# A change to a kernel

A Trainium2 kernel in raw Bass. Each change is traced through the code before it is run; then its result is given, and at the end why.

## The inputs

From the reference program:

~~~python
kernel_name = 'mk_perceiver_d2_seqx_r4_f9fba0'
~~~

The reference program's inputs, by name, type and shape:

~~~text
x: float32 [1, 256, 512]
ctx_2048: float32 [1, 4096, 512]
L0_xattn_Wq: float32 [512, 2048]
L0_xattn_Wk: float32 [512, 2048]
L0_xattn_Wv: float32 [512, 2048]
L0_xattn_Wo: float32 [2048, 512]
L0_attn_W_qkv: float32 [512, 1536]
L0_attn_W_out: float32 [512, 512]
L0_attn_b_out: float32 [512]
L0_ffn_W_up: float32 [512, 512]
L0_ffn_W_down: float32 [512, 512]
L0_ffn_W_gate: float32 [8, 512]
L0_ffn_W_expert: float32 [512, 512]
L1_xattn_W_qkv: float32 [1536, 512]
L1_xattn_W_o: float32 [512, 512]
L1_xattn_beta_q: float32 []
L1_xattn_beta_k: float32 []
L1_xattn_gate: float32 []
L1_xattn_log_tau: float32 []
L1_attn_W_qkv: float32 [512, 1536]
L1_attn_b_qkv: float32 [1536]
L1_attn_W_proj: float32 [512, 512]
L1_attn_b_proj: float32 [512]
L1_ffn_router_w: float32 [64, 512]
L1_ffn_w1: float32 [64, 192, 512]
L1_ffn_v1: float32 [64, 192, 512]
L1_ffn_w2: float32 [64, 192, 512]
~~~

## The kernel

This version passes the check below. Parts that the changes do not touch are left out, as marked.

~~~python
from contextlib import ExitStack
import numpy as np
import concourse.bass as bass
from concourse import mybir
F32 = mybir.dt.float32
F32R = mybir.dt.float32r
BF16 = mybir.dt.bfloat16
U32 = mybir.dt.uint32
ALU = mybir.AluOpType
ACT = mybir.ActivationFunctionType
AX = mybir.AxisListType
P = 128
T, D = 256, 512
TT, DT = T // P, D // P
NKV = 4096
KVT = NKV // P
CH = 512
NCH = NKV // CH
CT = CH // P
XH, XHD = 16, 128
SH, SHD = 16, 32
# ... lines 22 to 32 left out
def matmuls(e, dst, terms):
    for n, (lhs, rhs) in enumerate(terms):
        last = e.matmul(dst, lhs, rhs, start=(n == 0), stop=(n == len(terms) - 1))
    return last
def three_pass(pairs):
    return [t for (lh, ll), (rh, rl) in pairs for t in ((lh, rh), (ll, rh), (lh, rl))]
# ... lines 39 to 46 left out
def build(nc, a, out):
    ctx = ExitStack()
    with ctx:
        def sems(names):
            return [ctx.enter_context(nc.semaphore(n)) for n in names.split()]
# ... lines 52 to 67 left out
        vareps = sb("vareps", [P, TT])
        rstd = sb("rstd", [P, TT])
        small = sb("small", [P, 8])
        flags = sb("flags", [P, 8], mybir.dt.int32)
        banks = [ctx.enter_context(nc.psum_tensor(f"bank{i}", [P, 512], F32)) for i in range(6)]
        twin = ctx.enter_context(nc.psum_tensor("bank67", [P, 1024], F32))
        consts_set, = sems("consts_set")
        ln_var, ln_rstd, ln_xn, ln_turned, ln_xT, vector_step = sems("ln_var ln_rstd ln_xn ln_turned ln_xT vector_step")
        own = Steps(vector_step)
        IDENT_SET, ATT_SET, LOW_ONES, MASKS_SET, SLOTS_COUNTED, SLOTS_SET, H_ZEROED = 4, (8, 9), 10, 12, 15, 17, 18
        def gpsimd_constants(e):
            e.memset(ident[:], 0.0).then_inc(consts_set, 1)
            e.memset(ones_col[:], 1.0).then_inc(consts_set, 1)
            e.memset(half[:], -0.5).then_inc(consts_set, 1)
# ... lines 82 to 88 stand in the diff
            for i in range(TT):
# ... lines 90 to 95 stand in the diff
                                ALU.subtract, ALU.mult).then_inc(ln_xn, 1)
        def gpsimd_norm(e, n):
            if n == 0:
                e.wait_ge(consts_set, 3)
            e.wait_ge(ln_var, n + 1)
            e.tensor_tensor(rstd[:], vareps[:], half[:], ALU.pow).then_inc(ln_rstd, 1)
        def tensor_norm(e, n, xn):
            for i in range(TT):
                e.wait_ge(ln_xn, TT * n + i + 1)
                for c in range(DT):
                    t = e.transpose(banks[i][:, c * P:(c + 1) * P], xn[:, i, c * P:(c + 1) * P], ident[:])
                t.then_inc(ln_turned, 1)
        def scalar_norm(e, n):
            for i in range(TT):
                e.wait_ge(ln_turned, TT * n + i + 1)
                e.copy(xT[:, :, i * P:(i + 1) * P], banks[i][:].rearrange("p (c t) -> p c t", c=4)).then_inc(ln_xT, 1)
        cT_hi, cT_lo = place(0, ("cT_hi", [P, NCH, DT, CH], F32R), ("cT_lo", [P, NCH, DT, CH], F32R))
        (S, wqo_raw, wk_raw, wv_raw, wk_hi, wk_lo, wv_hi, wv_lo, q_hi, q_lo, k_hi, k_lo, v_hi, v_lo, vT,
         mx, esum, mrow, mxr, oT, esum_t, e_hi, e_lo) = place(
            WORK, ("S", [P, KVT, T], F32),
            ("wqo_raw", [P, D], F32), ("wk_raw", [P, DT, P], F32), ("wv_raw", [P, DT, P], F32),
            ("wk_hi", [P, DT, P], F32R), ("wk_lo", [P, DT, P], F32R), ("wv_hi", [P, DT, P], F32R), ("wv_lo", [P, DT, P], F32R),
            ("q_hi", [P, T], F32R), ("q_lo", [P, T], F32R), ("k_hi", [P, CH], F32R), ("k_lo", [P, CH], F32R),
            ("v_hi", [P, CH], F32R), ("v_lo", [P, CH], F32R), ("vT", [P, CH], F32),
            ("mx", [P, CT, T], F32), ("esum", [P, CT, T], F32), ("mrow", [P, T], F32), ("mxr", [P, T], F32),
            ("oT", [P, T], F32), ("esum_t", [P, T], F32),
            ("e_hi", [P, 2, CT, T], F32R), ("e_lo", [P, 2, CT, T], F32R))
        LANDING = WORK + 4 * (KVT * T + 7 * DT * P + 2 * T + 5 * CH + 2 * CT * T + 4 * T)
        ctx_raw = place(LANDING, *[(f"ctx_raw{i}", [P, DT, CH], F32) for i in range(2)])
        ctx_raw += place(WORK + 2 * KVT * T, *[(f"ctx_raw{i}", [P, DT, CH], F32) for i in (2, 3)])
        xn0 = mx[:].rearrange("p a t -> p (a t)").rearrange("p (i d) -> p i d", i=TT)
# ... lines 127 to 132 stand in the diff
            "q_projected q_rounded q_split k_projected k_rounded k_split")
        scored, s_stored, max_folded, max_ready, shifted, raised, e_rounded, e_split, e_summed = sems(
            "scored s_stored max_folded max_ready shifted raised e_rounded e_split e_summed")
        v_projected, v_moved, v_turned, v_rounded, v_split, weighed = sems(
            "v_projected v_moved v_turned v_rounded v_split weighed")
        o_moved, sum_folded, sum_ready, sum_inverted, y_projected, x_added = sems(
            "o_moved sum_folded sum_ready sum_inverted y_projected x_added")
        K_BANK, V_BANK, O_BANK, VT_BANK, Q_BANK, Y_BANKS = 0, 1, 2, 3, 4, (5, 4)
        qo_order = [("wq", 0), ("wq", 1), ("wq", 2)]
        for h in range(XH):
# ... lines 143 to 148 stand in the diff
            return (v_hi, v_lo, V_BANK) if n < NCH and n % 2 else (k_hi, k_lo, K_BANK)
        def v_place(n):
            return (k_hi, k_lo, K_BANK) if n >= NH - NCH and n % 2 else (v_hi, v_lo, V_BANK)
        def k_before(n):
            return n - 1 if 2 <= n <= NCH else n if n > NCH else 0
        def sync_cross(e):
            def load_qo(n):
                which, h = qo_order[n]
                e.dma_start(wq_raw if which == "wq" else wqo_raw[:], a[which][h]).then_inc(wqo_in, 16)
            def load_ctx(j):
                b, _ = landing[j]
                e.dma_start(ctx_raw[b][:], a["ctxT"][:, :, chunk(j)]).then_inc(ctx_in[b], 16)
            def load_wk(h):
                if h < XH:
                    if h:
                        e.wait_ge(wk_split, h)
                    e.dma_start(wk_raw[:], a["wk"][h]).then_inc(wk_in, 16)
            def load_wv(h):
                if h < XH:
# ... lines 168 to 192 stand in the diff
                    e.wait_ge(y_projected, h)
                    if loads < len(qo_order):
                        load_qo(loads)
                        loads += 1
                if h + 2 < XH:
                    e.wait_ge(q_projected, h + 3)
                    load_qo(loads)
                    loads += 1
                    load_wk(h + 3)
                if h < XH - 1:
                    load_wv(h + 2)
        def tensor_cross(e):
            def project_q(h):
                e.wait_ge(wqo_in, qo_value["wq", h])
                if h == 0:
                    e.wait_ge(ln_xT, TT)
                else:
                    e.wait_ge(q_split, h)
                if h >= 3:
                    e.wait_ge(x_added, TT * (h - 2))
                matmuls(e, banks[Q_BANK][:, 0:T], [(wq_raw[:, c, :], xT[:, c, :]) for c in range(DT)]).then_inc(q_projected, 1)
            def project_k(h, j):
# ... lines 215 to 230 stand in the diff
                e.wait_ge(k_split, n + 1)
                if j == 0:
                    e.wait_ge(q_split, h + 1)
                if n:
                    e.wait_ge(s_stored, n)
                for i in range(CT):
                    kk = slice(i * P, (i + 1) * P)
                    t = matmuls(e, twin[:, i * T:(i + 1) * T], three_pass([((hi[:, kk], lo[:, kk]), (q_hi[:], q_lo[:]))]))
                t.then_inc(scored, 1)
            def project_v(h, j):
                n = h * NCH + j
                _, _, b = v_place(n)
                if j == 0:
                    e.wait_ge(wv_split, h + 1)
                if n == 0:
                    e.wait_ge(k_split, NCH)
                elif n == NH - NCH + 1:
                    e.wait_ge(k_split, NH)
                else:
                    e.wait_ge(v_moved, n if n <= NH - NCH else n - 1)
                matmuls(e, banks[b][:], three_pass([
                    ((wv_hi[:, c, :], wv_lo[:, c, :]), (cT_hi[:, j, c, :], cT_lo[:, j, c, :])) for c in range(DT)
                ])).then_inc(v_projected, 1)
            def turn_v(h, j):
                n = h * NCH + j
                e.wait_ge(v_moved, n + 1)
                if n:
                    e.wait_ge(v_split, n)
                for i in range(CT):
                    t = e.transpose(banks[VT_BANK][:, i * P:(i + 1) * P], vT[:, i * P:(i + 1) * P], ident[:])
                t.then_inc(v_turned, 1)
            def weigh(h, j):
                n = h * NCH + j
                hi, lo, _ = v_place(n)
                e.wait_ge(v_split, n + 1)
                e.wait_ge(e_split, n + 1)
                if j == 0 and h:
                    e.wait_ge(sum_inverted, h)
                for i in range(CT):
                    kk = slice(i * P, (i + 1) * P)
                    for m, (l, r) in enumerate(((hi, e_hi), (lo, e_hi), (hi, e_lo))):
                        t = e.matmul(banks[O_BANK][:, 0:T], l[:, kk], r[:, j % 2, i, :],
                                     start=(j == 0 and i == 0 and m == 0), stop=(j == NCH - 1 and i == CT - 1 and m == 2))
                t.then_inc(weighed, 1)
            def finish_head(h):
                e.wait_ge(sum_folded, h + 1)
                e.wait_ge(o_moved, h + 1)
                for i in range(TT):
                    t = e.matmul(banks[O_BANK][:, T + i:T + i + 1], esum_t[:, i * P:(i + 1) * P], ones_col[:], start=True, stop=True)
                t.then_inc(sum_ready, 1)
                e.wait_ge(wqo_in, qo_value["wo", h])
                if h:
                    e.wait_ge(x_added, TT * h)
                e.wait_ge(q_split, min(h + 3, XH))
# ... lines 285 to 329 stand in the diff
                e.wait_ge(wk_in, 16 * (h + 1))
                if h:
                    e.wait_ge(k_projected, NCH * h)
                e.copy(wk_hi[:], wk_raw[:]).then_inc(wk_rounded, 1)
            def round_wv(h):
                e.wait_ge(wv_in, 16 * (h + 1))
                if h:
                    e.wait_ge(v_projected, NCH * h)
                e.copy(wv_hi[:], wv_raw[:]).then_inc(wv_rounded, 1)
            def round_q(h):
                e.wait_ge(q_projected, h + 1)
                if h:
                    e.wait_ge(scored, NCH * h)
# ... lines 343 to 350 stand in the diff
                e.wait_ge(k_projected, n + 1)
                if k_before(n):
                    e.wait_ge(scored, k_before(n))
                e.copy(hi[:], banks[b][:]).then_inc(k_rounded, 1)
            def store_scores(h, j):
                n = h * NCH + j
                e.wait_ge(scored, n + 1)
                if h:
# ... lines 359 to 365 stand in the diff
                Sj = S[:, j * CT:(j + 1) * CT, :]
                e.wait_ge(shifted, n + 1)
                e.activation(Sj, Sj, ACT.Exp).then_inc(raised, 1)
                if n >= 2:
                    e.wait_ge(weighed, n - 1)
                e.wait_ge(raised, n + 1)
                e.copy(e_hi[:, j % 2], Sj).then_inc(e_rounded, 1)
            def move_v(h, j):
                n = h * NCH + j
                _, _, b = v_place(n)
                e.wait_ge(v_projected, n + 1)
                if n:
                    e.wait_ge(v_turned, n)
                e.copy(vT[:], banks[b][:]).then_inc(v_moved, 1)
            def round_v(h, j):
                n = h * NCH + j
                hi, _, _ = v_place(n)
                e.wait_ge(v_turned, n + 1)
                if n == 0 or n == NH - NCH + 1:
                    e.wait_ge(scored, NCH if n == 0 else NH)
                else:
                    e.wait_ge(weighed, n if n <= NH - NCH else n - 1)
                e.copy(hi[:], banks[VT_BANK][:]).then_inc(v_rounded, 1)
            def move_o(h):
                e.wait_ge(weighed, NCH * (h + 1))
                if h:
                    e.wait_ge(y_projected, h)
# ... lines 393 to 411 stand in the diff
                    round_k(h + 1, j)
                    if j == NCH - 1 and h + 2 < XH:
                        round_wk(h + 2)
                    if j == 0 and h > 0:
                        move_o(h - 1)
                        move_v(h, j)
                    exponentials(h, j)
                    if j > 0 or h == 0:
                        move_v(h, j)
                    if j == NCH - 1:
                        round_wv(h + 1)
                    round_v(h, j)
                    store_scores(h + 1, j)
                if h + 2 < XH:
# ... lines 426 to 436 stand in the diff
                e.wait_ge(wk_rounded, h + 1)
                e.tensor_tensor(wk_lo[:], wk_raw[:], wk_hi[:].bitcast(F32), ALU.subtract).then_inc(wk_split, 1)
            def split_wv(h):
                e.wait_ge(wv_rounded, h + 1)
                e.tensor_tensor(wv_lo[:], wv_raw[:], wv_hi[:].bitcast(F32), ALU.subtract).then_inc(wv_split, 1)
            def split_q(h):
                e.wait_ge(q_rounded, h + 1)
                e.scalar_tensor_tensor(q_lo[:], banks[Q_BANK][:, 0:T], Q_SCALE, q_hi[:].bitcast(F32),
# ... lines 445 to 453 stand in the diff
                e.wait_ge(k_rounded, n + 1)
                e.tensor_tensor(lo[:], banks[b][:], hi[:].bitcast(F32), ALU.subtract).then_inc(k_split, 1)
            def keep_max(h, j):
                n = h * NCH + j
                Sj = S[:, j * CT:(j + 1) * CT, :]
                e.wait_ge(s_stored, n + 1)
                if j == 0:
                    if h == 0:
                        e.wait_ge(ln_turned, TT)
                    else:
                        e.wait_ge(max_folded, h)
                    own.done(e.tensor_copy(mx[:], Sj))
                else:
                    own.wait(e)
# ... lines 468 to 473 left out
            def shift(h, j):
                n = h * NCH + j
                Sj = S[:, j * CT:(j + 1) * CT, :]
                if j == 0:
                    e.wait_ge(max_ready, h + 1)
                e.tensor_tensor(Sj, Sj, mrow[:].unsqueeze(1).to_broadcast([P, CT, T]), ALU.subtract).then_inc(shifted, 1)
            def split_e(h, j):
                n = h * NCH + j
                e.wait_ge(e_rounded, n + 1)
                e.tensor_tensor(e_lo[:, j % 2], S[:, j * CT:(j + 1) * CT, :], e_hi[:, j % 2].bitcast(F32),
                                ALU.subtract).then_inc(e_split, 1)
# ... lines 485 to 494 left out
            def split_v(h, j):
                n = h * NCH + j
                hi, lo, _ = v_place(n)
                e.wait_ge(v_rounded, n + 1)
                e.tensor_tensor(lo[:], banks[VT_BANK][:], hi[:].bitcast(F32), ALU.subtract).then_inc(v_split, 1)
            def fold_sum(h):
                e.wait_ge(e_summed, NCH * (h + 1))
                if h:
                    e.wait_ge(sum_ready, h)
                e.tensor_reduce(esum_t[:], esum[:].rearrange("p a t -> p t a"), AX.X, ALU.add).then_inc(sum_folded, 1)
            def invert_sum(h):
                e.wait_ge(sum_ready, h + 1)
                if h:
                    e.wait_ge(x_added, TT * h)
                e.reciprocal(small[:, 0:TT], banks[O_BANK][:, T:T + TT]).then_inc(sum_inverted, 1)
            def add_head(h):
                e.wait_ge(y_projected, h + 1)
                e.wait_ge(sum_inverted, h + 1)
# ... lines 513 to 534 stand in the diff
                    if j:
                        shift(h, j)
                    split_k(h + 1, j)
                    if j == NCH - 1 and h + 2 < XH:
                        split_wk(h + 2)
# ... lines 540 to 569 stand in the diff
            add_head(h)
        def gpsimd_cross(e):
            for h in range(XH):
                e.wait_ge(max_folded, h + 1)
                if h:
                    e.wait_ge(shifted, NCH * h)
                e.partition_all_reduce(mrow[:], mxr[:], P, bass.bass_isa.ReduceOp.max).then_inc(max_ready, 1)
        CROSS_DONE = TT * XH
        SHG = P // SHD
        RING = 2 * SHG
        def att_memory(tag):
            return place(
                WORK, (f"{tag}w_qkv", [P, 3, DT, D], F32), (f"{tag}w_out", [P, DT, D], F32), (f"{tag}b_out", [P, D], F32),
                (f"{tag}b_qk", [P, 8], F32), (f"{tag}b_v", [P, D], F32), (f"{tag}xn", [P, TT, D], F32),
# ... lines 584 to 591 left out
        att_w_in = sems("att_wq_in att_wk_in att_wv_in")
        att_wout_in, att_b_in = sems("att_wout_in att_b_in")
        ATT_B, ATT_W = (16, 64), (16, 48)
        qk_projected, qk_moved, av_projected, av_moved = sems("qk_projected qk_moved av_projected av_moved")
        mag_found, mag_max, quant_scaled, quant_mag, quant_val, quant_done = sems(
            "mag_found mag_max quant_scaled quant_mag quant_val quant_done")
        as_done, as_max, as_negs, as_turned, as_moved, as_doneT, as_raised, as_weighed, ao_moved = sems(
            "as_done as_max as_negs as_turned as_moved as_doneT as_raised as_weighed ao_moved")
        att_out, att_added = sems("att_out att_added")
# ... lines 601 to 605 left out
        def head_rows(r):
            return slice(SHD * r, SHD * (r + 1))
# ... lines 608 to 635 left out
        def tensor_attention(e, k):
            w, w_out, _, _, _, xn, qkT, v, q8, k8, v8, eT, _, _, _, _ = att_mem[k]
            qs, ks, vs = (q8, k8, v8) if k == 0 else (qkT[:, 0:4, :], qkT[:, 4:8, :], v)
            base = SH * k
            def scores(f, heads):
                if heads[0]:
                    e.wait_ge(as_max, base + SHG * f + 1)
                elif f:
# ... lines 644 to 656 left out
            def scores_turned(f):
# ... lines 658 to 660 left out
                for kt in range(TT):
# ... lines 662 to 665 left out
                    for r in range(SHG):
                        three = slice(SHD * r, SHD * r + 3)
                        t = e.matmul(turned_bank(r)[:, kt * T:(kt + 1) * T], ones_bf[three, :], negsT[three, f % 2, :],
# ... lines 669 to 688 left out
            tensor_norm(e, n_norm, xn)
            e.wait_ge(ln_xT, TT * (n_norm + 1))
# ... lines 691 to 722 left out
        def att_mags(k):
            xn, eT = att_mem[k][5], att_mem[k][11]
            return eT[:, RING - 2:RING, :].rearrange("p a b -> p (a b)"), xn[:].rearrange("p i d -> p (i d)")
        def scalar_attention(e, k):
            _, _, _, b_qk, _, _, qkT, v, _, _, _, eT, _, _, _, sc = att_mem[k]
# ... lines 728 to 737 left out
            def move_qk(f):
                e.wait_ge(qk_projected, 4 * k + f // 2 + 1)
                if k == 0:
                    t = e.copy(qkT[:, f - 1:f + 1, :].rearrange("p a t -> p (a t)"), banks[f // 2][:])
# ... lines 742 to 745 left out
            def move_maxima(f):
# ... lines 747 to 749 left out
                e.copy(negsT[:, f % 2, :], turned_bank(0)[:, 0:T]).then_inc(as_moved, 1)
# ... lines 751 to 769 left out
            if k == 0:
                scale_to_e4m3(1)
                for i in range(TT):
                    e.wait_ge(av_projected, i + 1)
                    e.copy(v[:, i, :], banks[4 + i][:]).then_inc(av_moved, 1)
# ... lines 775 to 780 left out
        def vector_attention(e, k):
            _, _, b_out, _, b_v, xn, qkT, v, q8, k8, v8, _, inv, mx, rest, sc = att_mem[k]
# ... lines 783 to 796 left out
            def round_to_e4m3(n, o):
# ... lines 798 to 806 left out
                e.scalar_tensor_tensor(o, m, 1.5 * 2.0 ** 14, t, ALU.max, ALU.subtract).then_inc(quant_done, 1)
# ... lines 808 to 813 left out
            def split_maxima(f):
# ... lines 815 to 820 left out
                own.done(e.scalar_tensor_tensor(rest[:], mx[:, f % 2], -1.0, parts[:, :, :, 0], ALU.mult, ALU.subtract))
# ... lines 822 to 824 left out
                e.tensor_tensor(parts[:, :, :, 2], rest[:], parts[:, :, :, 1], ALU.subtract).then_inc(as_negs, 1)
# ... lines 826 to 835 left out
            vector_norm(e, 1 if k == 0 else 4, xn)
# ... lines 837 to 883 left out
        w_up, w_down, w_exp, _, hT, xn3, g3 = place(
# ... lines 885 to 887 left out
        landed = {"w_up": (wk_in, 16 * XH + 16), "w_down": (wv_in, 16 * XH + 16), "w_exp": (wqo_in, 16 * len(qo_order) + 16),
                  "w_gate": (x_in, 32), "w_q4": (att_w_in[0], 32), "w_o4": (att_w_in[1], 32), "scalars": (att_w_in[2], 32),
                  "router": (x_in, 48)}
        up_ready, up_moved, gate_ready, gate_best, gate_neg, gate_raised = sems(
            "up_ready up_moved gate_ready gate_best gate_neg gate_raised")
        exp_ready, exp_added, down_ready, ffn_added = sems("exp_ready exp_added down_ready ffn_added")
        def sync_ffn(e):
# ... lines 895 to 898 left out
            e.dma_start(w_gate[:], a["w_gate"]).then_inc(x_in, 16)
        def tensor_ffn(e):
            tensor_norm(e, 2, xn3)
            e.wait_ge(ln_xT, TT * 3)
# ... lines 903 to 908 left out
            for i in range(TT):
                tok = slice(i * P, (i + 1) * P)
# ... lines 911 to 936 left out
        def vector_ffn(e):
            e.wait_ge(att_added, TT)
            vector_norm(e, 2, xn3)
# ... lines 940 to 947 left out
                own.wait(e)
                own.done(e.tensor_scalar(g3[:, o + 14:o + 16], g3[:, o + 10:o + 12], g3[:, o + 13:o + 14], None, ALU.mult))
                own.wait(e)
                own.done(e.tensor_reduce(g3[:, o + 16:o + 17], g3[:, o + 14:o + 16], AX.X, ALU.add))
                e.wait_ge(exp_ready, i + 1)
                own.wait(e)
                e.scalar_tensor_tensor(x[:, i, :], banks[3][:], g3[:, o + 16:o + 17], x[:, i, :], ALU.mult, ALU.add).then_inc(exp_added, 1)
                e.wait_ge(down_ready, i + 1)
                e.wait_ge(exp_added, i + 1)
                e.tensor_tensor(x[:, i, :], banks[4][:], x[:, i, :], ALU.add).then_inc(ffn_added, 1)
        S1, ex4, cand, w_o4, qT_hi, qT_lo, sc4, w_q4, xn4, av = place(
            WORK, ("S1", [P, TT, NKV], F32), ("ex4", [P, NKV], F32), ("cand", [P, TT, CH], F32), ("w_o4", [P, DT, D], F32),
            ("qT_hi", [P, DT, T], F32R), ("qT_lo", [P, DT, T], F32R), ("sc4", [P, 64], F32),
            ("w_q4", [P, DT, D], F32), ("xn4", [P, TT, D], F32), ("av", [P, TT, D], F32))
# ... lines 962 to 968 stand in the diff
        over_found, over_all, threshold_set, full_done0, full_done1 = sems(
            "over_found over_all threshold_set full_done0 full_done1")
        full_done = (full_done0, full_done1)
        p_raised, p_kept, p_inverted, p_turns, p_moved = sems("p_raised p_kept p_inverted p_turns p_moved")
        m_weighed, av_ready, av_turned, av_back, m_out, mem_added = sems("m_weighed av_ready av_turned av_back m_out mem_added")
        BLK = 64
        BPC = CH // BLK
        ROUNDS = -(-CLIP // 8)
        LAST = (CLIP - 1) % 8
        QUARTERS = 4
        CPQ = NCH // QUARTERS
        sums4 = sc4[:, 48:48 + TT * QUARTERS].rearrange("p (i n) -> p i n", i=TT)
        def col4(lo, hi=None):
            return sc4[:, lo:(hi or lo + 1)]
        def best(i, lo, hi=None):
            return sc4[:, 16 + 16 * i + lo:16 + 16 * i + (hi or lo + 1)]
        def strided(n):
            first = n // BPC * CH + n % BPC
            return slice(first, n // BPC * CH + CH, BPC)
        def quarter(n):
            return slice(n * NKV // QUARTERS, (n + 1) * NKV // QUARTERS)
# ... lines 990 to 993 left out
        def sync_memory(e):
# ... lines 995 to 998 left out
            for j in range(NCH):
                e.wait_ge(m_scored, NCH + j + 1)
                e.dma_start(ctx_nat[:, CT * j:CT * (j + 1), :], a["ctx"][:, CT * j:CT * (j + 1), :]).then_inc(ctx_in[j // 2], 16)
        def tensor_memory(e):
            def score_tile(i):
                tok = slice(i * P, (i + 1) * P)
                for j in range(NCH):
# ... lines 1006 to 1008 left out
                    matmuls(e, banks[score4_bank(n)][:], three_pass([
                        ((qT_hi[:, c, tok], qT_lo[:, c, tok]), (cT_hi[:, j, c, :], cT_lo[:, j, c, :])) for c in range(DT)
# ... lines 1011 to 1019 left out
            def weigh_chunk(i, n):
                e.wait_ge(p_moved, i * NCH + n + 1)
                if i == 0 and n % 2 == 0:
                    e.wait_ge(ctx_in[n // 2], NAT_IN[n // 2])
# ... lines 1024 to 1039 left out
            e.wait_ge(ln_xT, TT * 4)
# ... lines 1041 to 1060 left out
        def scalar_memory(e):
            def store(i, j):
# ... lines 1063 to 1066 left out
                e.activation(S1[:, i, chunk(j)], banks[score4_bank(n)][:], ACT.Copy, scale=col4(12)).then_inc(m_stored, 1)
# ... lines 1068 to 1073 left out
            def move_back(i, n):
# ... lines 1075 to 1078 left out
                e.copy(pT[:, CT * n:CT * (n + 1), i * P:(i + 1) * P],
                       banks[s % 2][:].rearrange("p (c t) -> p c t", c=CT)).then_inc(p_moved, 1)
            def av_tile(i):
                e.wait_ge(av_turned, i + 1)
                e.copy(xT[:, :, i * P:(i + 1) * P], av_bank(i).rearrange("p (c t) -> p c t", c=DT)).then_inc(av_back, 1)
# ... lines 1084 to 1087 left out
            for f in range(1, DT, 2):
                e.wait_ge(q4_projected, f // 2 + 1)
                e.copy(qT_hi[:, f - 1:f + 1, :].rearrange("p a t -> p (a t)"), banks[f // 2][:]).then_inc(q4_rounded, 1)
# ... lines 1091 to 1105 left out
        def vector_memory(e):
# ... lines 1107 to 1164 left out
            vector_norm(e, 3, xn4)
# ... lines 1166 to 1180 left out
            for f in range(1, DT, 2):
                e.wait_ge(q4_rounded, f // 2 + 1)
                e.tensor_tensor(qT_lo[:, f - 1:f + 1, :].rearrange("p a t -> p (a t)"), banks[f // 2][:],
                                qT_hi[:, f - 1:f + 1, :].rearrange("p a t -> p (a t)").bitcast(F32), ALU.subtract).then_inc(q4_split, 1)
# ... lines 1185 to 1212 left out
        moe_in = sems(" ".join(f"moe_in{n}" for n in range(N_RING)))
        slots_out, slots_in, y_out = sems("slots_out slots_in y_out")
        xn_rounded, xn_split, routed, logits_moved, route_best, route_raised, route_masked = sems(
            "xn_rounded xn_split routed logits_moved route_best route_raised route_masked")
        ranked, slot_made, slot_turned, slot_moved, route_gate = sems("ranked slot_made slot_turned slot_moved route_gate")
        sel_made, gathered, xg_moved, gates_found, gates_moved = sems("sel_made gathered xg_moved gates_found gates_moved")
        hid_up, hid_silu, hid_made, hid_turned, hid_moved, hid_down = sems("hid_up hid_silu hid_made hid_turned hid_moved hid_down")
        y_rounded, y_split, selT_made, spread, y_added = sems("y_rounded y_split selT_made spread y_added")
# ... lines 1221 to 1224 left out
        halves = (slice(0, P // 2), slice(P // 2, P))
# ... lines 1226 to 1229 left out
        def gpsimd_slots(e):
# ... lines 1231 to 1236 left out
            for n, rows in enumerate(halves):
# ... lines 1238 to 1243 left out
        def sync_moe_weights(e):
# ... lines 1245 to 1248 left out
            e.dma_start(w_router[:], a["router"]).then_inc(x_in, 16)
        def sync_moe(e):
# ... lines 1251 to 1253 left out
            for s, rows in enumerate(halves):
# ... lines 1255 to 1262 left out
        def tensor_moe(e):
            def gather(g, c):
# ... lines 1265 to 1270 left out
                cols = slice(c * P, (c + 1) * P)
                matmuls(e, gather_bank(g, c), [(xn[:, i, cols], sel[:, g % 2, i, :]) for i in range(TT) for xn in (xn_hi, xn_lo)]).then_inc(gathered, 1)
            def find_gates(g):
# ... lines 1274 to 1278 left out
                for n in range(GROUP):
                    pair = slice(n * P, (n + 1) * P)
                    two = slice(EPP * (GROUP * g + n), EPP * (GROUP * g + n + 1))
# ... lines 1282 to 1284 left out
            def up(p):
# ... lines 1286 to 1289 left out
                for c in range(DT):
# ... lines 1291 to 1294 left out
                    for s, rows in enumerate(halves):
# ... lines 1296 to 1308 left out
            def down(p):
# ... lines 1310 to 1313 left out
                for s, rows in enumerate(halves):
# ... lines 1315 to 1325 left out
            e.wait_ge(ln_xT, TT * 6)
# ... lines 1327 to 1355 left out
        def scalar_moe(e):
            def move_xg(g, c):
# ... lines 1358 to 1360 left out
                e.copy(xg[:, g % 2, c, :], gather_bank(g, c)).then_inc(xg_moved, 1)
            def round_y(p):
# ... lines 1363 to 1365 left out
                e.copy(y_hi[:, p % 2, :], banks[Y_BANK[p % 2]][:]).then_inc(y_rounded, 1)
            scalar_norm(e, 5)
            e.wait_ge(routed, TT)
            e.copy(logit[:].rearrange("p i n -> p (i n)"), banks[2][:, 0:TT * E]).then_inc(logits_moved, 1)
# ... lines 1370 to 1373 left out
            e.copy(xn_hi[:], xn6[:]).then_inc(xn_rounded, 1)
# ... lines 1375 to 1387 left out
        def vector_moe(e):
            def make_sel(g):
# ... lines 1390 to 1392 left out
                experts = slice(EPP * GROUP * g, EPP * GROUP * (g + 1))
# ... lines 1394 to 1397 left out
            def move_gates(g):
# ... lines 1399 to 1401 left out
                for s, rows in enumerate(halves):
# ... lines 1403 to 1410 left out
            def make_hid(p):
# ... lines 1412 to 1422 left out
                for s, rows in enumerate(halves):
# ... lines 1424 to 1430 left out
            def split_y(p):
# ... lines 1432 to 1434 left out
                e.tensor_tensor(y_lo[:, p % 2, :], banks[Y_BANK[p % 2]][:], y_hi[:, p % 2, :].bitcast(F32), ALU.subtract).then_inc(y_split, 1)
            e.wait_ge(att_added, 2 * TT)
            vector_norm(e, 5, xn6)
# ... lines 1438 to 1454 left out
            e.tensor_tensor(xn_lo[:], xn6[:], xn_hi[:].bitcast(F32), ALU.subtract).then_inc(xn_split, 1)
# ... lines 1456 to 1485 left out
        def _(e):
# ... lines 1487 to 1493 left out
        def _(e):
# ... lines 1495 to 1501 left out
        def _(e):
# ... lines 1503 to 1509 left out
        def _(e):
# ... lines 1511 to 1524 left out
        def _(e):
# ... lines 1526 to 1534 left out
def kernel(**inputs):
# ... lines 1536 to 1544 left out
    laid = {
        "x": i["x"][0].reshape(TT, P, D).transpose(1, 0, 2),
        "ctxT": width_tiles(ctx.T), "ctx": ctx.reshape(KVT, P, D).transpose(1, 0, 2),
# ... lines 1548 to 1569 left out
~~~

## The check

Each version is built for the chip and then run in the instruction-level simulator with its race detector on. The run must end, and the outputs must be finite and agree with the reference within bounds. A version can fail by a data race, a semaphore race, a deadlock, NaN or inf, wrong values, a read of memory that it has not written, or a refusal by the build. The simulator fills memory that was never written with NaN and refuses most reads of bytes that still belong to an earlier tile.

## Change 1, to the kernel above

~~~diff
--- before.py
+++ after.py
@@ -82,7 +82,7 @@
             e.wait_ge(consts_set, 1)
             e.affine_select(out=ident[:], in_=ident[:], compare_op=ALU.not_equal, fill=1.0, base=0,
                             pattern=[[-1, P]], channel_multiplier=1).then_inc(consts_set, 1)
-        def vector_norm(e, n, xn):
+        def vector_norm(e, n, xn, meanwhile=None):
             for i in range(TT):
                 own.done(e.bn_stats(stats[:, i, :], x[:, i, :]))
             own.wait(e)
@@ -90,6 +90,8 @@
                 own.done(e.bn_aggr(meanvar[:, i, :], stats[:, i, :]))
             own.wait(e)
             e.tensor_scalar(vareps[:], meanvar[:, :, 1], EPS, None, ALU.add).then_inc(ln_var, 1)
+            if meanwhile:
+                meanwhile()
             e.wait_ge(ln_rstd, n + 1)
             for i in range(TT):
                 e.tensor_scalar(xn[:, i, :], x[:, i, :], meanvar[:, i, 0:1], rstd[:, i:i + 1],
@@ -127,6 +129,7 @@
         wq_raw = wqo_raw[:].rearrange("p (c m) -> p c m", c=DT)
         x_in, wqo_in, wk_in, wv_in = sems("x_in wqo_in wk_in wv_in")
         ctx_in = sems("ctx_in0 ctx_in1 ctx_in2 ctx_in3")
+        half_in, = sems("half_in")
         wk_rounded, wk_split, wv_rounded, wv_split, ctx_rounded, ctx_split = sems(
             "wk_rounded wk_split wv_rounded wv_split ctx_rounded ctx_split")
         q_projected, q_rounded, q_split, k_projected, k_rounded, k_split = sems(
@@ -143,6 +146,7 @@
             qo_order += [("wo", h)] + ([("wq", h + 3)] if h + 3 < XH else [])
         qo_value = {which: 16 * (n + 1) for n, which in enumerate(qo_order)}
         landing = {0: (0, 16), 1: (1, 16), 2: (2, 16), 3: (3, 16), 4: (0, 32), 5: (1, 32), 6: (0, 48), 7: (1, 48)}
+        CTX_HALVES = (slice(0, DT // 2), slice(DT // 2, DT))
         def chunk(j):
             return slice(j * CH, (j + 1) * CH)
         def k_place(n):
@@ -168,25 +172,26 @@
                     if h:
                         e.wait_ge(wv_split, h)
                     e.dma_start(wv_raw[:], a["wv"][h]).then_inc(wv_in, 16)
+            e.dma_start(x[:], a["x"]).then_inc(x_in, 16)
             load_wk(0)
-            load_ctx(0)
-            e.dma_start(x[:], a["x"]).then_inc(x_in, 16)
+            for cs, landed_half in zip(CTX_HALVES, (half_in, ctx_in[0])):
+                e.dma_start(ctx_raw[0][:, cs, :], a["ctxT"][:, cs, chunk(0)]).then_inc(landed_half, 16)
             load_qo(0)
             for j in range(1, 4):
                 load_ctx(j)
+            load_wk(1)
             load_wv(0)
-            load_wk(1)
-            e.wait_ge(ctx_split, 1)
+            e.wait_ge(ctx_split, 2)
             load_ctx(4)
             e.wait_ge(q_projected, 1)
             load_qo(1)
             for j in (5, 6, 7):
-                e.wait_ge(ctx_split, j - 3 if j == 5 else j - 1)
+                e.wait_ge(ctx_split, j - 2 if j == 5 else j)
                 load_ctx(j)
+            load_wv(1)
+            load_wk(2)
             e.wait_ge(q_projected, 2)
             load_qo(2)
-            load_wv(1)
-            load_wk(2)
             loads = 3
             for h in range(XH):
                 if h > 0:
@@ -215,16 +220,16 @@
                 n = h * NCH + j
                 if j == 0:
                     e.wait_ge(wk_split, h + 1)
-                if h == 0:
-                    e.wait_ge(ctx_split, j + 1)
-                    if j == 1:
-                        e.wait_ge(ln_xT, TT)
                 if k_before(n):
                     e.wait_ge(k_split, k_before(n))
                 _, _, b = k_place(n)
-                matmuls(e, banks[b][:], three_pass([
-                    ((wk_hi[:, c, :], wk_lo[:, c, :]), (cT_hi[:, j, c, :], cT_lo[:, j, c, :])) for c in range(DT)
-                ])).then_inc(k_projected, 1)
+                for c in range(DT):
+                    if h == 0 and (j > 0 and c == 0 or j == 0 and c % 2 == 0):
+                        e.wait_ge(ctx_split, j + 2 if j else c // 2 + 1)
+                    three = three_pass([((wk_hi[:, c, :], wk_lo[:, c, :]), (cT_hi[:, j, c, :], cT_lo[:, j, c, :]))])
+                    for m, (l, r) in enumerate(three):
+                        t = e.matmul(banks[b][:], l, r, start=(c == 0 and m == 0), stop=(c == DT - 1 and m == 2))
+                t.then_inc(k_projected, 1)
             def scores(h, j):
                 n = h * NCH + j
                 hi, lo, _ = k_place(n)
@@ -285,45 +290,47 @@
                 for i in range(TT):
                     t = e.matmul(banks[Y_BANKS[i]][:], oT[:, i * P:(i + 1) * P], wqo_raw[:], start=True, stop=True)
                 t.then_inc(y_projected, 1)
-            project_k(0, 0)
             e.wait_ge(consts_set, IDENT_SET)
-            e.wait_ge(k_rounded, 1)
-            e.wait_ge(k_split, 1)
             tensor_norm(e, 0, xn0)
             project_q(0)
+            project_k(0, 0)
             for j in range(NCH):
                 if j + 1 < NCH:
                     project_k(0, j + 1)
+                else:
+                    project_q(1)
                 scores(0, j)
-            project_q(1)
             for h in range(XH - 1):
                 for j in range(NCH):
                     project_k(h + 1, j)
-                    if j == 0 and h > 0:
-                        weigh(h - 1, NCH - 1)
+                    if j == 0:
+                        if h > 0:
+                            weigh(h - 1, NCH - 1)
                         project_v(h, j)
-                        finish_head(h - 1)
                     elif j == 1:
                         project_v(h, j)
                         weigh(h, j - 1)
                     else:
-                        if j > 0:
-                            weigh(h, j - 1)
+                        weigh(h, j - 1)
                         project_v(h, j)
                     scores(h + 1, j)
                     turn_v(h, j)
+                    if j == 0 and h > 0:
+                        finish_head(h - 1)
                     if j == NCH // 2 and h + 2 < XH:
                         project_q(h + 2)
             h = XH - 1
+            project_v(h, 0)
+            weigh(h - 1, NCH - 1)
+            turn_v(h, 0)
+            project_v(h, 1)
+            finish_head(h - 1)
             for j in range(NCH):
-                project_v(h, j)
-                if j:
-                    weigh(h, j - 1)
-                else:
-                    weigh(h - 1, NCH - 1)
-                    finish_head(h - 1)
-                turn_v(h, j)
-            weigh(h, NCH - 1)
+                if j + 2 < NCH:
+                    project_v(h, j + 2)
+                if j + 1 < NCH:
+                    turn_v(h, j + 1)
+                weigh(h, j)
             finish_head(h)
         def scalar_cross(e):
             def round_wk(h):
@@ -343,8 +350,12 @@
                 e.activation(q_hi[:], banks[Q_BANK][:, 0:T], ACT.Copy, scale=Q_SCALE).then_inc(q_rounded, 1)
             def round_ctx(j):
                 b, value = landing[j]
-                e.wait_ge(ctx_in[b], value)
-                e.copy(cT_hi[:, j], ctx_raw[b][:]).then_inc(ctx_rounded, 1)
+                for n, cs in enumerate(CTX_HALVES if j == 0 else (slice(0, DT),)):
+                    if j == 0 and n == 0:
+                        e.wait_ge(half_in, 16)
+                    else:
+                        e.wait_ge(ctx_in[b], value)
+                    e.copy(cT_hi[:, j, cs], ctx_raw[b][:, cs]).then_inc(ctx_rounded, 1)
             def round_k(h, j):
                 n = h * NCH + j
                 hi, _, b = k_place(n)
@@ -359,7 +370,7 @@
                     e.wait_ge(e_split, n - NCH + 1)
                     e.wait_ge(e_summed, n - NCH + 1)
                 elif j == NCH // 2:
-                    e.wait_ge(ctx_split, 4)
+                    e.wait_ge(ctx_split, 5)
                 e.copy(S[:, j * CT:(j + 1) * CT, :].rearrange("p a t -> p (a t)"), twin[:]).then_inc(s_stored, 1)
             def exponentials(h, j):
                 n = h * NCH + j
@@ -393,19 +404,21 @@
                 e.copy(oT[:], banks[O_BANK][:, 0:T]).then_inc(o_moved, 1)
             round_wk(0)
             round_ctx(0)
+            scalar_norm(e, 0)
+            round_ctx(1)
+            round_q(0)
             round_k(0, 0)
-            scalar_norm(e, 0)
-            round_q(0)
-            round_ctx(1)
             round_ctx(2)
             for j in range(NCH):
                 if j + 1 < NCH:
                     round_k(0, j + 1)
+                if j + 1 == NCH - 1:
+                    round_wk(1)
                 if j + 3 < NCH:
                     round_ctx(j + 3)
+                elif j + 3 == NCH:
+                    round_wv(0)
                 store_scores(0, j)
-            round_wv(0)
-            round_wk(1)
             round_q(1)
             for h in range(XH - 1):
                 for j in range(NCH):
@@ -426,11 +439,13 @@
                     round_q(h + 2)
             h = XH - 1
             for j in range(NCH):
-                move_v(h, j)
                 if j == 0:
+                    move_v(h, 0)
                     move_o(h - 1)
                 exponentials(h, j)
                 round_v(h, j)
+                if j + 1 < NCH:
+                    move_v(h, j + 1)
             move_o(h)
         def vector_cross(e):
             def split_wk(h):
@@ -445,9 +460,10 @@
                                        ALU.mult, ALU.subtract).then_inc(q_split, 1)
             def split_ctx(j):
                 b, _ = landing[j]
-                e.wait_ge(ctx_rounded, j + 1)
-                e.tensor_tensor(cT_lo[:, j], ctx_raw[b][:], cT_hi[:, j].bitcast(F32),
-                                ALU.subtract).then_inc(ctx_split, 1)
+                for n, cs in enumerate(CTX_HALVES if j == 0 else (slice(0, DT),)):
+                    e.wait_ge(ctx_rounded, j + 2 if j else n + 1)
+                    e.tensor_tensor(cT_lo[:, j, cs], ctx_raw[b][:, cs], cT_hi[:, j, cs].bitcast(F32),
+                                    ALU.subtract).then_inc(ctx_split, 1)
             def split_k(h, j):
                 n = h * NCH + j
                 hi, lo, b = k_place(n)
@@ -513,22 +529,23 @@
                 for i in range(TT):
                     e.scalar_tensor_tensor(x[:, i, :], banks[Y_BANKS[i]][:], small[:, i:i + 1], x[:, i, :],
                                            ALU.mult, ALU.add).then_inc(x_added, 1)
-            split_wk(0)
+            e.wait_ge(x_in, 16)
+            vector_norm(e, 0, xn0, lambda: split_wk(0))
             split_ctx(0)
+            split_ctx(1)
+            split_q(0)
             split_k(0, 0)
-            e.wait_ge(x_in, 16)
-            vector_norm(e, 0, xn0)
-            split_q(0)
-            split_ctx(1)
             split_ctx(2)
             for j in range(NCH):
                 if j + 1 < NCH:
                     split_k(0, j + 1)
+                if j + 1 == NCH - 1:
+                    split_wk(1)
                 if j + 3 < NCH:
                     split_ctx(j + 3)
+                elif j + 3 == NCH:
+                    split_wv(0)
                 keep_max(0, j)
-            split_wv(0)
-            split_wk(1)
             split_q(1)
             for h in range(XH - 1):
                 for j in range(NCH):
@@ -540,30 +557,31 @@
                     if j == 0:
                         if h > 0:
                             fold_sum(h - 1)
-                            invert_sum(h - 1)
                         shift(h, j)
+                    if j == 1 and h > 0:
+                        add_head(h - 1)
                     split_e(h, j)
                     sum_e(h, j)
-                    if j == 0 and h > 0:
-                        add_head(h - 1)
                     if j == NCH - 1:
                         split_wv(h + 1)
                     split_v(h, j)
                     keep_max(h + 1, j)
+                    if j == 0 and h > 0:
+                        invert_sum(h - 1)
                 if h + 2 < XH:
                     split_q(h + 2)
             h = XH - 1
+            fold_sum(h - 1)
+            shift(h, 0)
+            shift(h, 1)
             for j in range(NCH):
+                split_e(h, j)
+                split_v(h, j)
                 if j == 0:
-                    fold_sum(h - 1)
                     invert_sum(h - 1)
-                    shift(h, 0)
-                if j + 1 < NCH:
-                    shift(h, j + 1)
-                split_e(h, j)
-                if j == 0:
                     add_head(h - 1)
-                split_v(h, j)
+                if j + 2 < NCH:
+                    shift(h, j + 2)
                 sum_e(h, j)
             fold_sum(h)
             invert_sum(h)
@@ -962,7 +980,7 @@
         whole, = place(WORK + 4 * (TT * NKV + NKV + TT * CH + DT * D + 2 * DT * T + 64), ("whole", [P, NKV], F32))
         ctx_nat, = place(0, ("ctx_nat", [P, KVT, D], F32))
         pT, = place(64 * KB, ("pT", [P, KVT, T], F32))
-        NAT_IN = [16 * sum(b == n for b, _ in landing.values()) + 32 for n in range(4)]
+        NAT_IN = [max(value for b, value in landing.values() if b == n) + 32 for n in range(4)]
         coef_raised, coef_ready, q4_projected, q4_rounded, q4_split = sems(
             "coef_raised coef_ready q4_projected q4_rounded q4_split")
         m_scored, m_stored, m_kept, best_max = sems("m_scored m_stored m_kept best_max")
~~~

### Trace

1. Diff in order.
- `vector_norm` gains `meanwhile`, called after the `ln_var` increment.
- New semaphore `half_in`; new `CTX_HALVES` splits the DT axis into 0:2 and 2:4.
- Sync: x is loaded first and chunk 0 in two DMAs; `ctx_split` thresholds shift; `load_wk(1)`, `load_wv(1)`, `load_wk(2)` move.
- `project_k`: per-c waits and explicit start/stop; the `ln_xT` wait is gone.
- Tensor prelude, head loop and last head are reordered (banks 0, 1, 2, 3, 4, 5).
- Scalar and vector: `round_ctx`/`split_ctx` in halves; prelude, loop and last head reordered.
- `store_scores` threshold goes 4 to 5; `NAT_IN` is rewritten.

2. Do the chunk 0 halves land before they are read? The first DMA posts `half_in` 16, the second `ctx_in[0]` 16. `round_ctx(0)` waits `half_in` 16 for c 0:2, then `ctx_in[0]` 16 for c 2:4. One DMA per semaphore, so neither wait can be filled by a mixture, the hazard the Trainium skill's DMA page describes for two transfers in flight on one semaphore. Chunk 4 posts to `ctx_in[0]` only after `ctx_split` 2, which needs both halves. Closed.

3. Counts. `ctx_rounded` and `ctx_split` reach 2 after chunk 0 and j+2 after chunk j, 9 in all. `split_ctx` waits 1, 2, then j+2. Buffer reuse:
- `load_ctx(4)` waits 2 (chunk 0 split).
- `load_ctx(5)` waits 3 (chunk 1 split).
- `load_ctx(6)` waits 6 (chunk 4 split).
- `load_ctx(7)` waits 7 (chunk 5 split).
S chunks 4 to 7 lie over ctx_raw2/3; `store_scores(0,4)` waits 5, meaning chunks 0 to 3 are split. `NAT_IN` is max 48, 48, 16, 16 plus 32, that is 80, 80, 48, 48, equal to the old sums. Any use of these counts in left-out lines cannot be checked.

4. `project_k`. For h=0, j=0 it waits 1 at c=0 and 2 at c=2; for j=7 it waits 9 at c=0. Start is on the first of 12 matmuls and stop on c=3, m=2. The term order is that of `three_pass`. The group is unbroken in its bank.

5. Does dropping the bank 0/1 waits race with the norm? `tensor_norm` transposes into banks 0 and 1 and `scalar_norm` reads them. `project_q(0)` waits `ln_xT` 2, and `project_k(0,0)` (bank 0) and `project_k(0,1)` (bank 1) follow on the tensor queue. Both reads are complete by then. Nobody used bank 0 before the norm now, so the removed `k_rounded`/`k_split` waits guard nothing.

6. Prelude progress. Vector: waits x, statistics, `split_wk(0)` waiting `wk_rounded` 1, which scalar posts first. Then xn, the transposes, `scalar_norm` (scalar has already rounded both halves), `split_ctx(0)`, `split_ctx(1)` fed by scalar's `round_ctx(1)`, then q and k. Scalar `round_q(0)` needs `q_projected` 1 and `round_k(0,0)` needs `ctx_split` 2; both precede it. `meanwhile` touches none of vareps, meanvar or rstd. x is waited for before `bn_stats`. `keep_max(0,0)` overwrites xn0 only after `ln_turned` 2. No cycle.

7. Weight moves. At j=5 scalar `round_wv(0)` needs `wv_in` 16; sync's `load_wk(1)` before it needs only `wk_split` 1. At j=6 `round_wk(1)` waits `k_projected` 8; tensor issues `project_k(0,7)` in that trip before `scores(0,6)`. `split_wk(1)` waits `wk_rounded` 2. Sync's `load_wv(1)` waits `wv_split` 1 and `load_wk(2)` waits `wk_split` 2; all ctx loads were issued earlier, so j=5 and j=6 are reachable. `project_q(1)` before `scores(0,7)` needs `q_split` 1 and wq1, loaded after `q_projected` 1. It writes bank 4 after `q_split` 1, and `round_q(1)` still waits `scored` 8 before replacing q_hi.

8. Head loop, h=1, j=0. Tensor: `project_k(2,0)`, `weigh(0,7)`, `project_v(1,0)`, `scores(2,0)`, `turn_v(1,0)`, `finish_head(0)`. Vector: `split_k`, `fold_sum(0)`, `shift`, `split_e`, `sum_e`, `split_v`, `keep_max(2,0)`, `invert_sum(0)`. Does `keep_max` or `invert_sum` block tensor? `turn_v(1,0)` needs `v_moved` 9, posted before `exponentials(1,0)`, and `v_split` 8. `finish_head(0)` needs `sum_folded` 1 and `o_moved` 1, both posted earlier. `sum_ready` follows, then `sum_inverted` 1. Tensor's `weigh(1,0)` in trip j=1 waits `sum_inverted` 1 before clearing bank 2, and `finish_head` waits `o_moved`, so the bank 2 accesses are ordered.

9. `add_head(0)` at j=1 follows `split_k(2,1)`, which tensor feeds after `finish_head(0)`. It needs `y_projected` 1. wo0 is loaded after `q_projected` 3, from h=0 j=4; `q_split` 3 comes at the end of h=0. Bank 4 is rewritten by `project_q(3)` only after `x_added` 2. `small` is rewritten by `invert_sum(1)` after `x_added` 2. `oT` is rewritten after `y_projected`. Ordered.

10. Last head, n=120 to 127. Tensor: `project_v` 120 waits `v_moved` 120; `weigh` 119; `turn_v` 120 waits `v_moved` 121; `project_v` 121 (bank 0) waits `k_split` 128; `finish_head(14)`. Loop j=0: `project_v` 122 (bank 1) waits `v_moved` 121, so 120 has left bank 1; `turn_v` 121 waits `v_moved` 122 and `v_split` 121; `weigh` 120. Scalar: `move_v` 120, `move_o(14)`, exp 120, `round_v` 120, `move_v` 121 after `v_turned` 121, so vT is free. A middle trip: `round_v` 122 waits `weighed` 121 and `v_turned` 123; tensor supplies them in trips 0 and 1. At j=7 only `weigh` 127 remains.

11. Vector in that head: `shift` of 120 and 121 is done before the loop, so exp 120 and 121 can run. `invert_sum(14)` waits `sum_ready` 15, which needs `o_moved` 15 and `sum_folded` 15, both supplied without later vector work. `add_head(14)` needs wo14, loaded after `y_projected` 14, and `q_split` 16, long met. `shift(15,2)` follows; j+2 reaches 7 at j=5. `fold_sum(14)` precedes `sum_e(15,0)`; the body of `sum_e` is left out, but that relative order is kept.

12. Forecast: counts, buffer reuse and bank hand-overs all close. The riskiest new access is `project_k(0,0)` writing bank 0 straight after the norm, closed by `e.wait_ge(ln_xT, TT)` in `project_q(0)`. The next is `finish_head` behind `scores` and `turn_v`, closed by `o_moved` and `sum_inverted`. The version should pass.

Verdict before the run: it passes the check (chance of passing: 88 in 100).

### Result

The version passed the check. It also gave the right result on a Trainium2 chip.

## Why change 1 passed

A near version failed with a semaphore race:

~~~text
SemaphoreRace: Activation (I-13283) waits for semaphore $111 ctx_in0 >= 16, which can be met by SP (I-16379) (incremented it to 16) and also by SP (I-16380) (incremented it to 32): on hardware the wait may pass after either.
~~~

From that version to this one:

~~~diff
--- before.py
+++ after.py
@@ -130,4 +130,5 @@
         x_in, wqo_in, wk_in, wv_in = sems("x_in wqo_in wk_in wv_in")
         ctx_in = sems("ctx_in0 ctx_in1 ctx_in2 ctx_in3")
+        half_in, = sems("half_in")
         wk_rounded, wk_split, wv_rounded, wv_split, ctx_rounded, ctx_split = sems(
             "wk_rounded wk_split wv_rounded wv_split ctx_rounded ctx_split")
@@ -145,5 +146,5 @@
             qo_order += [("wo", h)] + ([("wq", h + 3)] if h + 3 < XH else [])
         qo_value = {which: 16 * (n + 1) for n, which in enumerate(qo_order)}
-        landing = {0: (0, 32), 1: (1, 16), 2: (2, 16), 3: (3, 16), 4: (0, 48), 5: (1, 32), 6: (0, 64), 7: (1, 48)}
+        landing = {0: (0, 16), 1: (1, 16), 2: (2, 16), 3: (3, 16), 4: (0, 32), 5: (1, 32), 6: (0, 48), 7: (1, 48)}
         CTX_HALVES = (slice(0, DT // 2), slice(DT // 2, DT))
         def chunk(j):
@@ -174,6 +175,6 @@
             e.dma_start(x[:], a["x"]).then_inc(x_in, 16)
             load_wk(0)
-            for cs in CTX_HALVES:
-                e.dma_start(ctx_raw[0][:, cs, :], a["ctxT"][:, cs, chunk(0)]).then_inc(ctx_in[0], 16)
+            for cs, landed_half in zip(CTX_HALVES, (half_in, ctx_in[0])):
+                e.dma_start(ctx_raw[0][:, cs, :], a["ctxT"][:, cs, chunk(0)]).then_inc(landed_half, 16)
             load_qo(0)
             for j in range(1, 4):
@@ -351,5 +352,8 @@
                 b, value = landing[j]
                 for n, cs in enumerate(CTX_HALVES if j == 0 else (slice(0, DT),)):
-                    e.wait_ge(ctx_in[b], value if j else 16 * (n + 1))
+                    if j == 0 and n == 0:
+                        e.wait_ge(half_in, 16)
+                    else:
+                        e.wait_ge(ctx_in[b], value)
                     e.copy(cT_hi[:, j, cs], ctx_raw[b][:, cs]).then_inc(ctx_rounded, 1)
             def round_k(h, j):
~~~

The easiest place to break was chunk 0, now landed by two DMAs issued back to back with no wait between them. The first half posts to `half_in` and the second to `ctx_in[0]`. `round_ctx(0)` does `e.wait_ge(half_in, 16)` before copying c 0:2, then waits `ctx_in[0]` for 16 before c 2:4. The next increment of `ctx_in[0]` belongs to `load_ctx(4)`, held by `e.wait_ge(ctx_split, 2)`, so each 16 has one possible source.

The near version sent both halves to `ctx_in[0]` and waited `16 * (n + 1)`. The message names that pair: the Activation wait for 16 can be met by SP I-16379 or by I-16380. The differing lines are `zip(CTX_HALVES, (half_in, ctx_in[0]))`, the `half_in` wait, and `landing` back at 16, 32, 48 for buffer 0.

The deciding rule is stated by the message. The Trainium skill's DMA page, on why a DMA increments by 16, gives the hardware reason: engines finish independently, so two DMAs in flight on one semaphore can fill a count before the first has landed. It asks for one semaphore per in-flight slot. That the near version would read stale data on a chip is likely, not run.

The trace in hindsight. The forecast was right. Step 2 decided it: one DMA per semaphore, "so neither wait can be filled by a mixture", with chunk 4 held behind `ctx_split` 2. The recounted thresholds hold: 2, 3, 6, 7 for the chunk loads, 5 for `store_scores`, and 80, 80, 48, 48 for `NAT_IN`. Step 3 left open the uses of these counts in unprinted lines, and step 11 leaned on the unprinted body of `sum_e`; the simulator and chip runs passed with both. Step 12 ranked `project_k(0,0)` on bank 0 as the riskiest access, while the near run shows the split landing was the place that did break.

To carry over. When one DMA is split into two that are in flight together and consumers wait for the parts separately, check that each part has its own semaphore, and that the next increment of either semaphore is ordered after the wait it could satisfy, or after the increments that this wait counts.
